# First full version of an edge-weighted GNN message layer with residual and layer norm: gather, per-edge MLP, one-hot scatter, fold, normalisation, in raw engine blocks

A Trainium2 kernel in raw Bass, reviewed for correctness before it was run.

## The reference

~~~python
import numpy as np
import jax
import jax.numpy as jnp
def _softmax(x, axis=-1):
    return jax.nn.softmax(x, axis=axis)
def _gelu(x):
    return jax.nn.gelu(x, approximate=True)
def _silu(x):
    return jax.nn.silu(x)
def _sigmoid(x):
    return jax.nn.sigmoid(x)
def _layernorm(x, axis=-1, eps=1e-05):
    m = jnp.mean(x, axis=axis, keepdims=True)
    v = jnp.var(x, axis=axis, keepdims=True)
    return (x - m) / jnp.sqrt(v + eps)
def _scatter_add(tgt, idx, src, axis=0):
    return tgt.at[idx].add(src)
def _segment_sum(src, seg, n):
    return jax.ops.segment_sum(src, seg, n)
kernel_name = 'mk_gnn_resnorm_d1_gnn_r8_656762'
def setup_inputs(seed: int=0):
    np.random.seed(seed)
    _w = jnp.asarray
    def _rec_inputs():
        import jax
        import jax.numpy as jnp
        _gk = jax.random.key(seed)
        x = -0.0005121 + 1.001 * jax.random.normal(jax.random.fold_in(_gk, 1), (12500, 32), jnp.float32)
        src = jax.random.randint(jax.random.fold_in(_gk, 2), (400000,), 0, 12500, jnp.int32)
        dst = jnp.minimum((12500 * jax.random.uniform(jax.random.fold_in(_gk, 3), (400000,)) ** 2.0).astype(jnp.int32), 99999)
        _o = jnp.argsort(dst, stable=True)
        src = src[_o]
        dst = dst[_o]
        edge_attr_32 = 0.000216709 + 1.00012 * jax.random.normal(jax.random.fold_in(_gk, 11), (400000, 32), jnp.float32)
        edge_attr_4 = 0.000714719 + 1.00021 * jax.random.normal(jax.random.fold_in(_gk, 12), (400000, 4), jnp.float32)
        return (x, src, dst, edge_attr_32, edge_attr_4)
    x, src, dst, edge_attr_32, edge_attr_4 = _rec_inputs()
    def _L0_gnn_setup():
        import jax, jax.numpy as jnp
        import numpy as np
        MUL = 8
        N_NODES = 12500
        N_EDGES = 100000
        EDGE_DIM = 32
        MLP_DIM = 64
        W_NUMEL = 4 * MUL * MUL
        ALPHA = 0.25
        C110 = 1.0 / np.sqrt(3.0)
        SI_SCALE = 1.0 / np.sqrt(MUL)
        key = jax.random.key(seed)
        ks = jax.random.split(key, 10)
        node_attr = jax.random.normal(ks[0], (N_NODES, 4 * MUL), dtype=jnp.float32)
        edge_index = jax.random.randint(ks[1], (2, N_EDGES), 0, N_NODES, dtype=jnp.int64)
        edge_sh = jax.random.normal(ks[2], (N_EDGES, 4), dtype=jnp.float32)
        edge_feat = jax.random.normal(ks[3], (N_EDGES, EDGE_DIM), dtype=jnp.float32)
        W1 = jax.random.normal(ks[4], (EDGE_DIM, MLP_DIM), dtype=jnp.float32) / np.sqrt(EDGE_DIM)
        b1 = jnp.zeros((MLP_DIM,), dtype=jnp.float32)
        W2 = jax.random.normal(ks[5], (MLP_DIM, W_NUMEL), dtype=jnp.float32) / np.sqrt(MLP_DIM)
        b2 = jnp.zeros((W_NUMEL,), dtype=jnp.float32)
        si_w0 = jax.random.normal(ks[6], (MUL, MUL), dtype=jnp.float32)
        si_w1 = jax.random.normal(ks[7], (MUL, MUL), dtype=jnp.float32)
        return {'node_attr': node_attr, 'edge_index': edge_index, 'edge_sh': edge_sh, 'edge_feat': edge_feat, 'W1': W1, 'b1': b1, 'W2': W2, 'b2': b2, 'si_w0': si_w0, 'si_w1': si_w1}
    _L0_gnn_all = _L0_gnn_setup()
    _L0_gnn_in = {k: v for k, v in _L0_gnn_all.items() if k in ('W1', 'b1', 'W2', 'b2', 'si_w0', 'si_w1')}
    del _L0_gnn_all
    return {'x': x, 'src': src, 'dst': dst, 'edge_attr_32': edge_attr_32, 'edge_attr_4': edge_attr_4, 'L0_gnn_W1': _L0_gnn_in['W1'], 'L0_gnn_b1': _L0_gnn_in['b1'], 'L0_gnn_W2': _L0_gnn_in['W2'], 'L0_gnn_b2': _L0_gnn_in['b2'], 'L0_gnn_si_w0': _L0_gnn_in['si_w0'], 'L0_gnn_si_w1': _L0_gnn_in['si_w1']}
def reference(x, src, dst, edge_attr_32, edge_attr_4, L0_gnn_W1, L0_gnn_b1, L0_gnn_W2, L0_gnn_b2, L0_gnn_si_w0, L0_gnn_si_w1):
    import jax
    import jax.numpy as jnp
    def _L0_gnn_ref(node_attr, edge_index, edge_sh, edge_feat, W1, b1, W2, b2, si_w0, si_w1):
        import jax, jax.numpy as jnp
        import numpy as np
        MUL = 8
        N_NODES = 12500
        N_EDGES = 100000
        EDGE_DIM = 32
        MLP_DIM = 64
        W_NUMEL = 4 * MUL * MUL
        ALPHA = 0.25
        C110 = 1.0 / np.sqrt(3.0)
        SI_SCALE = 1.0 / np.sqrt(MUL)
        n = node_attr.shape[0]
        e = edge_sh.shape[0]
        h = jax.nn.relu(edge_feat @ W1 + b1)
        w = (h @ W2 + b2).reshape(e, 4, MUL, MUL)
        w_000, w_011, w_101, w_110 = (w[:, 0], w[:, 1], w[:, 2], w[:, 3])
        s = node_attr[:, :MUL]
        v = node_attr[:, MUL:].reshape(n, MUL, 3)
        src, dst = (edge_index[0], edge_index[1])
        s_e = s[src]
        v_e = v[src]
        sh0 = edge_sh[:, 0]
        sh1 = edge_sh[:, 1:4]
        m0 = ALPHA * (jnp.einsum('ei,eio->eo', s_e * sh0[:, None], w_000) + C110 * jnp.einsum('eim,em,eio->eo', v_e, sh1, w_110))
        m1 = ALPHA * (jnp.einsum('ei,em,eio->eom', s_e, sh1, w_011) + jnp.einsum('eim,eio->eom', v_e * sh0[:, None, None], w_101))
        out0 = jax.ops.segment_sum(m0, dst, num_segments=n)
        out1 = jax.ops.segment_sum(m1.reshape(e, MUL * 3), dst, num_segments=n).reshape(n, MUL, 3)
        out0 = out0 + SI_SCALE * (s @ si_w0)
        out1 = out1 + SI_SCALE * jnp.einsum('nim,io->nom', v, si_w1)
        return jnp.concatenate([out0, out1.reshape(n, MUL * 3)], axis=-1)
    edge_index = jnp.stack([src, dst])
    x = _layernorm(x + _L0_gnn_ref(x, edge_index, edge_attr_4, edge_attr_32, L0_gnn_W1, L0_gnn_b1, L0_gnn_W2, L0_gnn_b2, L0_gnn_si_w0, L0_gnn_si_w1), axis=-1)
    return x
_drawn_inputs = setup_inputs
def setup_inputs(seed=0):
    import zlib
    import numpy as np
    out = dict(_drawn_inputs(seed))
    spreads = {'L0_gnn_b1': (0.0, 0.1), 'L0_gnn_b2': (0.0, 0.1)}
    factors = {}
    for name, (base, spread) in spreads.items():
        noise = np.random.default_rng([zlib.crc32(name.encode()), seed]).standard_normal(out[name].shape)
        drawn = base * np.exp(spread * noise) if base else spread * noise
        out[name] = jnp.asarray(drawn.astype(out[name].dtype))
    for name, factor in factors.items():
        out[name] = (out[name] * factor).astype(out[name].dtype)
    return out
~~~

## The kernel

A first version; none has passed the check yet.

The kernel streams sorted edges in batches of 512. It gathers source rows by indirect DMA, runs the per-edge MLP on TensorE, forms tensor-product messages on VectorE, and scatters each batch into a 64-node window with a one-hot matmul that is added into an SBUF accumulator. A check on the device decides whether every batch fits its window, and otherwise selects a per-edge path. Afterwards ten node steps fold the accumulator with the self-interaction, add the residual and apply layer norm. Ordering is by hand-written semaphores, with a `dve.drain()` on the per-edge path.

~~~python
from contextlib import ExitStack
import concourse.bass as bass
from concourse import mybir
P = 128
F32 = mybir.dt.float32
I32 = mybir.dt.int32
ALU = mybir.AluOpType
ACT = mybir.ActivationFunctionType
AX_X = mybir.AxisListType.X
MUL = 8
TILES = 4
BATCH = TILES * P
UNROLL = 4
LOAD = 2
WINDOW = 64
HALF = MUL // 2 * MUL
NODE_J = 10
NODE_STEP = NODE_J * P
ALPHA = 0.25
EPS = 1e-5
W101, W000, W110, W011, W_ALL = 0, 64, 128, 192, 256
S_COL, ROW = 3 * MUL, 4 * MUL
B_COL = ROW
T_COL = 5 * HALF
MSG = T_COL + 3 * MUL
CHUNK_B = MSG - P
C_EYE, C_IOTA, C_FOLD_A, C_FOLD_B, C_ALL = 0, 128, 192, 224, 256
def at_least(eng, sem, value):
    if not isinstance(value, int) or value > 0:
        eng.wait_ge(sem, value)
def build(nc, x_rows, x_nodes, x_cols, src, dst, dst_first, dst_rows, feat, sh, w1, b1, w2, b2,
          self_in_w, consts, out):
    n_nodes = out.shape[0]
    n_batches = dst_first.shape[1]
    n_iters = n_batches // UNROLL
    n_steps = x_nodes.shape[0] // NODE_STEP
    nodes_pad = n_steps * NODE_STEP
    assert n_batches % UNROLL == 0 and n_iters >= 3 and n_steps >= 2
    assert nodes_pad >= n_nodes + WINDOW
    last_rows = n_nodes - (n_steps - 1) * NODE_STEP
    assert last_rows % NODE_J == 0
    with ExitStack() as ctx:
        def sb(name, shape, dt=F32):
            return ctx.enter_context(nc.sbuf_tensor(name, shape, dt))
        def psum(name, shape):
            return ctx.enter_context(nc.psum_tensor(name, shape, F32))
        def sem(name):
            return ctx.enter_context(nc.semaphore(name))
        cst = sb("cst", [P, C_ALL])
        w1_sb = sb("w1_sb", [32, 64])
        b1_sb = sb("b1_sb", [64, 1])
        w2_sb = sb("w2_sb", [65, W_ALL])
        self_w = sb("self_w", [32, 32])
        self_ws = sb("self_ws", [32, 32])
        zero_row = sb("zero_row", [P, 1])
        one_col = sb("one_col", [P, 1])
        eps_col = sb("eps_col", [P, 1])
        dst_sb = sb("dst_sb", [P, n_batches * TILES], I32)
        first_sb = sb("first_sb", [P, n_batches], I32)
        neg_local = sb("neg_local", [P, n_batches * TILES])
        span = sb("span", [P, 4])
        worst = sb("worst", [1, 2])
        general = sb("general", [1, 1], I32)
        src_slot = [sb(f"src_slot{s}", [P, LOAD * TILES], I32) for s in range(2)]
        feat_slot = [sb(f"feat_slot{s}", [32, LOAD * BATCH]) for s in range(2)]
        sh_slot = [sb(f"sh_slot{s}", [P, LOAD, TILES, 4]) for s in range(2)]
        rows = sb("rows", [P, UNROLL, TILES, ROW])
        hidden = [sb(f"hidden{s}", [65, BATCH]) for s in range(2)]
        inputs = [sb(f"inputs{s}", [P, TILES, ROW + MUL]) for s in range(2)]
        v_sh1 = sb("v_sh1", [P, TILES, 3, MUL])
        prod = sb("prod", [P, TILES, 5, MUL * MUL])
        prod_s = sb("prod_s", [P, TILES, MUL, MUL])
        sum_s = sb("sum_s", [P, TILES, MUL])
        msg = [sb(f"msg{s}", [P, TILES, MSG]) for s in range(2)]
        dist = sb("dist", [P, TILES, WINDOW])
        onehot = [sb(f"onehot{s}", [P, TILES, WINDOW]) for s in range(2)]
        acc = sb("acc", [P, 2, nodes_pad])
        stage = [sb(f"stage{s}", [P, 2, NODE_J, P]) for s in range(2)]
        xc_sb = [sb(f"xc_sb{s}", [32, NODE_STEP]) for s in range(2)]
        xn_sb = [sb(f"xn_sb{s}", [P, NODE_J, ROW]) for s in range(2)]
        res = sb("res", [P, NODE_J, ROW])
        cen = sb("cen", [P, NODE_J, ROW])
        sqr = sb("sqr", [P, NODE_J, ROW])
        mean = sb("mean", [P, 2, NODE_J])
        std = sb("std", [P, 3, NODE_J])
        y_sb = [sb(f"y_sb{s}", [P, NODE_J, ROW]) for s in range(2)]
        hid_ps = [psum(f"hid_ps{s}", [64, BATCH]) for s in range(2)]
        w_ps = [psum(f"w_ps{s}", [P, TILES, W_ALL]) for s in range(2)]
        win_ps = psum("win_ps", [P, 2, 512])
        consts_in = sem("consts_in")
        dst_in = sem("dst_in")
        self_in = sem("self_in")
        src_in = [sem(f"src_in{s}") for s in range(2)]
        feat_in = [sem(f"feat_in{s}") for s in range(2)]
        sh_in = [sem(f"sh_in{s}") for s in range(2)]
        gathered = [sem(f"gathered{u}") for u in range(UNROLL)]
        zeroed = sem("zeroed")
        acc_zeroed = sem("acc_zeroed")
        checked = sem("checked")
        flag_ready = sem("flag_ready")
        viol_ready = sem("viol_ready")
        viol_row = sem("viol_row")
        hid_ready = sem("hid_ready")
        relu_done = sem("relu_done")
        w_ready = sem("w_ready")
        scaled = sem("scaled")
        dist_done = sem("dist_done")
        onehot_ready = sem("onehot_ready")
        v_sh1_done = sem("v_sh1_done")
        prod_v_done = sem("prod_v_done")
        b_done = sem("b_done")
        prod_s_done = sem("prod_s_done")
        prods_done = sem("prods_done")
        sum_s_done = sem("sum_s_done")
        halves_done = sem("halves_done")
        msg_ready = sem("msg_ready")
        scattered = sem("scattered")
        acc_done = sem("acc_done")
        added = sem("added")
        staged = sem("staged")
        nodes_in = [sem(f"nodes_in{s}") for s in range(2)]
        folded = sem("folded")
        norm = sem("norm")
        squared = sem("squared")
        rooted = sem("rooted")
        y_ready = sem("y_ready")
        y_out = [sem(f"y_out{s}") for s in range(2)]
        block = ctx.enter_context(nc.Block())
        def eye(n):
            return cst[:, C_EYE:C_EYE + n]
        iota = cst[:, C_IOTA:C_IOTA + WINDOW]
        def iterations(eng, step):
            step(0, True, False)
            with eng.Fori(1, n_iters - 1) as i:
                step(i, False, False)
            step(n_iters - 1, False, True)
        def node_steps(eng, step):
            with eng.Fori(0, n_steps - 3, 2) as k:
                step(k, 0, False)
                step(k + 1, 1, False)
            step(n_steps - 2, 0, False)
            step(n_steps - 1, 1, True)
        @block.sync
        def _(sp):
            def load_src(k, s):
                w = LOAD * TILES
                sp.dma_start(src_slot[s][:, :], src[:, bass.ds(k * w, w)]).then_inc(src_in[s], 16)
            def load_edges(k, s):
                w = LOAD * BATCH
                sp.dma_start(feat_slot[s][:, :], feat[:, bass.ds(k * w, w)]).then_inc(feat_in[s], 16)
                w = LOAD * TILES * 4
                sp.dma_start(sh_slot[s][:, :, :, :].rearrange("p b t c -> p (b t c)"),
                             sh[:, bass.ds(k * w, w)]).then_inc(sh_in[s], 16)
            load_src(0, 0)
            load_src(1, 1)
            sp.dma_start(dst_sb[:, :], dst).then_inc(dst_in, 16)
            sp.dma_start(first_sb[:, :], dst_first.broadcast_to([P, n_batches])).then_inc(dst_in, 16)
            for to, what in ((cst[:, :], consts), (w1_sb[:, :], w1), (b1_sb[:, :], b1),
                             (w2_sb[0:64, :], w2), (w2_sb[64:65, :], b2)):
                sp.dma_start(to, what).then_inc(consts_in, 16)
            load_edges(0, 0)
            sp.dma_start(self_w[:, :], self_in_w).then_inc(self_in, 16)
            def free_edges(n):
                at_least(sp, hid_ready, n)
                at_least(sp, msg_ready, n)
            def step(i):
                sp.wait_ge(gathered[0], 64 * i + 64)
                sp.wait_ge(gathered[1], 64 * i + 64)
                load_src(2 * i + 2, 0)
                free_edges(4 * i)
                load_edges(2 * i + 1, 1)
                sp.wait_ge(gathered[2], 64 * i + 64)
                sp.wait_ge(gathered[3], 64 * i + 64)
                load_src(2 * i + 3, 1)
                free_edges(4 * i + 2)
                load_edges(2 * i + 2, 0)
            step(0)
            with sp.Fori(1, n_iters - 1) as i:
                step(i)
            free_edges(n_batches - 4)
            load_edges(2 * n_iters - 1, 1)
            def nodes(k, s, last):
                if isinstance(k, int) and k < 2:
                    pass
                elif True:
                    sp.wait_ge(norm, 4 * k - 4)
                    sp.wait_ge(folded, k - 1)
                sp.dma_start(xc_sb[s][:, :], x_cols[:, bass.ds(k * NODE_STEP, NODE_STEP)]).then_inc(nodes_in[s], 16)
                sp.dma_start(xn_sb[s][:, :, :].rearrange("p j c -> p (j c)"),
                             x_nodes[bass.ds(k * NODE_STEP, NODE_STEP), :].rearrange("(p j) c -> p (j c)", p=P)
                             ).then_inc(nodes_in[s], 16)
            def results(k, s, last):
                sp.wait_ge(y_ready, k + 1)
                n = last_rows if last else NODE_STEP
                sp.dma_start(out[bass.ds(k * NODE_STEP, n), :].rearrange("(p j) c -> p (j c)", j=NODE_J),
                             y_sb[s][0:n // NODE_J, :, :].rearrange("p j c -> p (j c)")).then_inc(y_out[s], 16)
            nodes(0, 0, False)
            nodes(1, 1, False)
            with sp.Fori(0, n_steps - 3, 2) as k:
                results(k, 0, False)
                nodes(k + 2, 0, False)
                results(k + 1, 1, False)
                nodes(k + 3, 1, False)
            results(n_steps - 2, 0, False)
            results(n_steps - 1, 1, True)
            sp.wait_ge(y_out[0], 16 * (n_steps // 2))
            sp.wait_ge(y_out[1], 16 * (n_steps // 2))
        @block.gpsimd
        def _(pool):
            def step(i, first, last):
                for u in range(UNROLL):
                    if u % LOAD == 0:
                        pool.wait_ge(src_in[u // LOAD], 16 * i + 16)
                    at_least(pool, scaled, 4 * i + u - 3)
                    at_least(pool, prods_done, 4 * i + u - 3)
                    for t in range(TILES):
                        at = (u % LOAD) * TILES + t
                        pool.indirect_dma_start(
                            out=rows[:, u, t, :], out_offset=None, in_=x_rows,
                            in_offset=bass.IndirectOffsetOnAxis(ap=src_slot[u // LOAD][:, at:at + 1], axis=0),
                        ).then_inc(gathered[u], 16)
            iterations(pool, step)
        @block.tensor
        def _(pe):
            def hidden_layer(i, u):
                i, u = i + u // UNROLL, u % UNROLL
                slot = u // LOAD
                pe.wait_ge(feat_in[slot], 16 * i + 16)
                at_least(pe, relu_done, 4 * i + u - 1)
                at = (u % LOAD) * BATCH
                pe.matmul(hid_ps[u % 2][:, :], w1_sb[:, :], feat_slot[slot][:, at:at + BATCH],
                          start=True, stop=True).then_inc(hid_ready, 1)
            def edge_weights(i, u):
                i, u = i + u // UNROLL, u % UNROLL
                pe.wait_ge(relu_done, 4 * i + u + 1)
                at_least(pe, prods_done, 4 * i + u - 1)
                for t in range(TILES):
                    mm = pe.matmul(w_ps[u % 2][:, t, :], hidden[u % 2][:, t * P:(t + 1) * P],
                                   w2_sb[:, :], start=True, stop=True)
                mm.then_inc(w_ready, 1)
            def scatter(i, u, slow):
                m, hot = msg[u % 2], onehot[u % 2]
                pe.wait_ge(msg_ready, 4 * i + u + 1)
                if slow:
                    at_least(pe, acc_done, 4 * i + u)
                    for t in range(TILES):
                        to = win_ps[:, t // 2, (t % 2) * 256:(t % 2) * 256 + 256]
                        pe.matmul(to[:, 0:P], m[:, t, 0:P], eye(P), start=True, stop=True)
                        mm = pe.matmul(to[0:CHUNK_B, P:2 * P], m[:, t, P:MSG], eye(P), start=True, stop=True)
                    mm.then_inc(scattered, 1)
                    return
                pe.wait_ge(onehot_ready, 4 * i + u + 1)
                at_least(pe, acc_done, 4 * i + u - 1)
                for t in range(TILES):
                    pe.matmul(win_ps[:, u % 2, 0:WINDOW], m[:, t, 0:P], hot[:, t, :],
                              start=(t == 0), stop=(t == TILES - 1))
                for t in range(TILES):
                    mm = pe.matmul(win_ps[0:CHUNK_B, u % 2, WINDOW:2 * WINDOW], m[:, t, P:MSG], hot[:, t, :],
                                   start=(t == 0), stop=(t == TILES - 1))
                mm.then_inc(scattered, 1)
            def edges(slow):
                pe.wait_ge(consts_in, 16 * 5)
                pe.wait_ge(zeroed, 3)
                hidden_layer(0, 0)
                edge_weights(0, 0)
                hidden_layer(0, 1)
                def step(i, first, last):
                    for u in range(UNROLL):
                        if not last or u + 1 < UNROLL:
                            edge_weights(i, u + 1)
                        if not last or u + 2 < UNROLL:
                            hidden_layer(i, u + 2)
                        scatter(i, u, slow)
                iterations(pe, step)
            pe.wait_ge(consts_in, 16 * 5)
            pe.wait_ge(viol_ready, 1)
            pe.matmul(win_ps[0:1, 0, 0:P], span[:, 3:4], eye(P), start=True, stop=True).then_inc(viol_row, 1)
            pe.wait_ge(flag_ready, 1)
            flag = pe.value_load(general[0:1, 0:1], min_val=0, max_val=1)
            with pe.If(flag == 0):
                edges(False)
            with pe.Else():
                edges(True)
            def fold(k, s, last):
                pe.wait_ge(staged, k + 1)
                pe.wait_ge(nodes_in[s], 16 * (k - s) + 32)
                if not (isinstance(k, int) and k < 2):
                    pe.wait_ge(norm, 4 * k - 7)
                for j in range(NODE_J):
                    to = hid_fold[s][:, j, :]
                    pe.matmul(to, stage[s][:, 0, j, :], cst[:, C_FOLD_A:C_FOLD_A + ROW], start=True, stop=False)
                    pe.matmul(to, stage[s][0:CHUNK_B, 1, j, :], cst[0:CHUNK_B, C_FOLD_B:C_FOLD_B + ROW],
                              start=False, stop=False)
                    mm = pe.matmul(to, xc_sb[s][:, j:NODE_STEP:NODE_J], self_ws[:, :], start=False, stop=True)
                mm.then_inc(folded, 1)
            hid_fold = [w_ps[s][:, 0:2, :].rearrange("p t c -> p (t c)")[:, 0:NODE_J * ROW]
                        .rearrange("p (j c) -> p j c", c=ROW) for s in range(2)]
            pe.wait_ge(checked, 6)
            fold(0, 0, False)
            fold(1, 1, False)
            with pe.Fori(2, n_steps - 1, 2) as k:
                fold(k, 0, False)
                fold(k + 1, 1, False)
        @block.scalar
        def _(act):
            act.wait_ge(zeroed, 1)
            act.activation(acc[:, 1, :], zero_row[:, 0:1].broadcast_to([P, nodes_pad]), ACT.Copy).then_inc(acc_zeroed, 1)
            def relu(i, u):
                i, u = i + u // UNROLL, u % UNROLL
                act.wait_ge(hid_ready, 4 * i + u + 1)
                at_least(act, w_ready, 4 * i + u - 1)
                act.activation(hidden[u % 2][0:64, :], hid_ps[u % 2][:, :], ACT.Relu,
                               bias=b1_sb[:, 0:1]).then_inc(relu_done, 1)
            def scale_rows(i, u):
                i, u = i + u // UNROLL, u % UNROLL
                act.wait_ge(gathered[u], 64 * i + 64)
                if u % LOAD == 0:
                    act.wait_ge(sh_in[u // LOAD], 16 * i + 16)
                at_least(act, prods_done, 4 * i + u - 1)
                for t in range(TILES):
                    op = act.activation(inputs[u % 2][:, t, 0:ROW], rows[:, u, t, :], ACT.Copy,
                                        scale=sh_slot[u // LOAD][:, u % LOAD, t, 0:1])
                op.then_inc(scaled, 1)
            def distances(i, u):
                for t in range(TILES):
                    op = act.activation(dist[:, t, :], iota, ACT.Abs,
                                        bias=neg_local[:, bass.ds((4 * i + u) * TILES + t, 1)])
                op.then_inc(dist_done, 1)
            def one_hot(i, u):
                act.wait_ge(dist_done, 4 * i + u + 1)
                at_least(act, scattered, 4 * i + u - 1)
                act.activation(onehot[u % 2][:, :, :], dist[:, :, :], ACT.Relu,
                               bias=one_col[:, 0:1], scale=-1.0).then_inc(onehot_ready, 1)
            def edges(slow):
                act.wait_ge(consts_in, 16 * 5)
                relu(0, 0)
                scale_rows(0, 0)
                def step(i, first, last):
                    for u in range(UNROLL):
                        if not slow:
                            distances(i, u)
                        if not last or u + 1 < UNROLL:
                            relu(i, u + 1)
                            scale_rows(i, u + 1)
                        if not slow:
                            one_hot(i, u)
                iterations(act, step)
            act.wait_ge(flag_ready, 1)
            flag = act.value_load(general[0:1, 0:1], min_val=0, max_val=1)
            with act.If(flag == 0):
                edges(False)
            with act.Else():
                edges(True)
            def stage_nodes(k, s, last):
                if not (isinstance(k, int) and k < 2):
                    act.wait_ge(folded, k - 1)
                act.activation(stage[s][:, :, :, :],
                               acc[:, :, bass.ds(k * NODE_STEP, NODE_STEP)].rearrange("p c (n j) -> p c j n", j=NODE_J),
                               ACT.Copy).then_inc(staged, 1)
            def layer_norm(k, s, last):
                act.wait_ge(norm, 4 * k + 3)
                act.activation(sqr[:, :, :], cen[:, :, :], ACT.Square).then_inc(squared, 1)
                act.wait_ge(norm, 4 * k + 4)
                act.activation(std[:, 1, :], std[:, 0, :], ACT.Sqrt, bias=eps_col[:, 0:1],
                               scale=1.0 / ROW).then_inc(rooted, 1)
            act.wait_ge(acc_done, n_batches)
            stage_nodes(0, 0, False)
            stage_nodes(1, 1, False)
            with act.Fori(0, n_steps - 3, 2) as k:
                layer_norm(k, 0, False)
                stage_nodes(k + 2, 0, False)
                layer_norm(k + 1, 1, False)
                stage_nodes(k + 3, 1, False)
            layer_norm(n_steps - 2, 0, False)
            layer_norm(n_steps - 1, 1, True)
        @block.vector
        def _(dve):
            dve.memset(zero_row[:, :], 0.0).then_inc(zeroed, 1)
            for s in range(2):
                dve.memset(hidden[s][64:65, :], 1.0).then_inc(zeroed, 1)
            dve.memset(one_col[:, :], 1.0).then_inc(zeroed, 1)
            dve.memset(eps_col[:, :], EPS).then_inc(zeroed, 1)
            dve.memset(acc[:, 0, :], 0.0).then_inc(zeroed, 1)
            for b in range(2):
                dve.memset(win_ps[:, b, :], 0.0).then_inc(zeroed, 1)
            dve.wait_ge(dst_in, 32)
            dve.tensor_tensor(neg_local[:, :].rearrange("p (b t) -> p b t", t=TILES),
                              first_sb[:, :].unsqueeze(2).broadcast_to([P, n_batches, TILES]),
                              dst_sb[:, :].rearrange("p (b t) -> p b t", t=TILES),
                              ALU.subtract).then_inc(checked, 1)
            dve.wait_ge(checked, 1)
            dve.tensor_reduce(span[:, 0:1], neg_local[:, :], AX_X, ALU.max).then_inc(checked, 1)
            dve.tensor_reduce(span[:, 1:2], neg_local[:, :], AX_X, ALU.min).then_inc(checked, 1)
            dve.wait_ge(checked, 3)
            dve.tensor_scalar(span[:, 2:3], span[:, 1:2], -1.0, float(1 - WINDOW), ALU.mult, ALU.add).then_inc(checked, 1)
            dve.wait_ge(checked, 4)
            dve.wait_ge(zeroed, 8)
            dve.tensor_tensor(span[:, 3:4], span[:, 0:1], span[:, 2:3], ALU.max).then_inc(viol_ready, 1)
            dve.wait_ge(viol_row, 1)
            dve.tensor_reduce(worst[:, 0:1], win_ps[0:1, 0, 0:P], AX_X, ALU.max).then_inc(checked, 1)
            dve.wait_ge(checked, 5)
            dve.tensor_scalar(general[:, :], worst[:, 0:1], 0.0, None, ALU.is_gt).then_inc(flag_ready, 1)
            dve.wait_ge(self_in, 16)
            dve.tensor_scalar(self_ws[:, :], self_w[:, :], float(MUL) ** -0.5, None, ALU.mult).then_inc(checked, 1)
            def messages(i, u):
                g = 4 * i + u
                shv = sh_slot[u // LOAD][:, u % LOAD, :, :]
                r, y, w, m = rows[:, u, :, :], inputs[u % 2], w_ps[u % 2], msg[u % 2]
                dve.wait_ge(gathered[u], 64 * i + 64)
                if u % LOAD == 0:
                    dve.wait_ge(sh_in[u // LOAD], 16 * i + 16)
                dve.tensor_tensor(v_sh1[:, :, :, :], r[:, :, 0:S_COL].rearrange("p t (m i) -> p t m i", m=3),
                                  shv[:, :, 1:4].unsqueeze(3).broadcast_to([P, TILES, 3, MUL]),
                                  ALU.mult).then_inc(v_sh1_done, 1)
                dve.wait_ge(w_ready, g + 1)
                dve.tensor_tensor(prod_s[:, :, :, :],
                                  w[:, :, W011:W_ALL].rearrange("p t (i o) -> p t i o", o=MUL),
                                  r[:, :, S_COL:ROW].unsqueeze(3).broadcast_to([P, TILES, MUL, MUL]),
                                  ALU.mult).then_inc(prod_s_done, 1)
                dve.wait_ge(v_sh1_done, g + 1)
                dve.tensor_reduce(y[:, :, B_COL:B_COL + MUL], v_sh1[:, :, :, :].rearrange("p t m i -> p t i m"),
                                  AX_X, ALU.add).then_inc(b_done, 1)
                dve.wait_ge(scaled, g + 1)
                dve.tensor_tensor(
                    prod[:, :, 0:3, :].rearrange("p t m (i o) -> p t m i o", o=MUL),
                    w[:, :, W101:W000].rearrange("p t (i o) -> p t i o", o=MUL).unsqueeze(2)
                    .broadcast_to([P, TILES, 3, MUL, MUL]),
                    y[:, :, 0:S_COL].rearrange("p t (m i) -> p t m i", m=3).unsqueeze(4)
                    .broadcast_to([P, TILES, 3, MUL, MUL]), ALU.mult).then_inc(prod_v_done, 1)
                dve.wait_ge(b_done, g + 1)
                dve.tensor_tensor(
                    prod[:, :, 3:5, :].rearrange("p t b (i o) -> p t (b i) o", o=MUL),
                    w[:, :, W000:W011].rearrange("p t (i o) -> p t i o", o=MUL),
                    y[:, :, S_COL:ROW + MUL].unsqueeze(3).broadcast_to([P, TILES, 2 * MUL, MUL]),
                    ALU.mult).then_inc(prods_done, 1)
                dve.wait_ge(prod_s_done, g + 1)
                dve.tensor_reduce(sum_s[:, :, :], prod_s[:, :, :, :].rearrange("p t i o -> p t o i"),
                                  AX_X, ALU.add).then_inc(sum_s_done, 1)
                dve.wait_ge(prod_v_done, g + 1)
                dve.wait_ge(prods_done, g + 1)
                at_least(dve, scattered, g - 1)
                dve.tensor_tensor(m[:, :, 0:T_COL].rearrange("p t (b c) -> p t b c", c=HALF),
                                  prod[:, :, :, 0:HALF], prod[:, :, :, HALF:2 * HALF],
                                  ALU.add).then_inc(halves_done, 1)
                dve.wait_ge(sum_s_done, g + 1)
                dve.tensor_tensor(m[:, :, T_COL:MSG].rearrange("p t (m o) -> p t m o", m=3),
                                  sum_s[:, :, :].unsqueeze(2).broadcast_to([P, TILES, 3, MUL]),
                                  shv[:, :, 1:4].unsqueeze(3).broadcast_to([P, TILES, 3, MUL]),
                                  ALU.mult).then_inc(msg_ready, 1)
            def accumulate(i, u, slow):
                g = 4 * i + u
                if slow:
                    dve.wait_ge(scattered, g + 1)
                    for t in range(TILES):
                        col = (t % 2) * 256
                        with dve.Fori(0, P) as e:
                            node = dve.value_load(dst_rows[:, bass.ds(g * BATCH + t * P + e, 1)],
                                                  min_val=0, max_val=n_nodes - 1)
                            to = acc[:, :, bass.ds(node, 1)]
                            column = win_ps[:, t // 2, bass.ds(e + col, P + 1)][:, 0:P + 1:P].unsqueeze(2)
                            dve.tensor_tensor(to, to, column, ALU.add)
                            dve.drain()
                    dve.sem_inc(acc_done, 1)
                    return
                node = dve.value_load(first_sb[0:1, bass.ds(g, 1)], min_val=0, max_val=n_nodes - 1)
                dve.wait_ge(scattered, g + 1)
                to = acc[:, :, bass.ds(node, WINDOW)]
                dve.tensor_tensor(to, to, win_ps[:, u % 2, 0:2 * WINDOW].rearrange("p (c n) -> p c n", c=2),
                                  ALU.add).then_inc(acc_done, 1)
            def edges(slow):
                dve.wait_ge(acc_zeroed, 1)
                def step(i, first, last):
                    for u in range(UNROLL):
                        messages(i, u)
                        if not first or u > 0:
                            if not slow:
                                at_least(dve, acc_done, 4 * i + u - 1)
                            accumulate(i, u - 1, slow)
                iterations(dve, step)
                if not slow:
                    dve.wait_ge(acc_done, n_batches - 1)
                accumulate(n_iters - 1, UNROLL - 1, slow)
            flag = dve.value_load(general[0:1, 0:1], min_val=0, max_val=1)
            with dve.If(flag == 0):
                edges(False)
            with dve.Else():
                edges(True)
            def layer_norm(k, s, last):
                ps = w_ps[s][:, 0:2, :].rearrange("p t c -> p (t c)")[:, 0:NODE_J * ROW].rearrange("p (j c) -> p j c", c=ROW)
                dve.wait_ge(nodes_in[s], 16 * (k - s) + 32)
                dve.wait_ge(folded, k + 1)
                dve.tensor_tensor(res[:, :, :], ps, xn_sb[s][:, :, :], ALU.add).then_inc(norm, 1)
                dve.wait_ge(norm, 4 * k + 1)
                dve.tensor_reduce(mean[:, 0, :], res[:, :, :], AX_X, ALU.add).then_inc(norm, 1)
                dve.wait_ge(norm, 4 * k + 2)
                dve.scalar_tensor_tensor(out=cen[:, :, :], in0=mean[:, 0, :].unsqueeze(2).broadcast_to([P, NODE_J, ROW]),
                                         scalar=-1.0 / ROW, in1=res[:, :, :], op0=ALU.mult,
                                         op1=ALU.add).then_inc(norm, 1)
                dve.wait_ge(squared, k + 1)
                dve.tensor_reduce(std[:, 0, :], sqr[:, :, :], AX_X, ALU.add).then_inc(norm, 1)
                dve.wait_ge(rooted, k + 1)
                dve.reciprocal(std[:, 2, :], std[:, 1, :]).then_inc(checked, 1)
                dve.wait_ge(checked, k + 7)
                if not (isinstance(k, int) and k < 2):
                    dve.wait_ge(y_out[s], 8 * (k - s))
                dve.tensor_tensor(y_sb[s][:, :, :], cen[:, :, :],
                                  std[:, 2, :].unsqueeze(2).broadcast_to([P, NODE_J, ROW]),
                                  ALU.mult).then_inc(y_ready, 1)
            layer_norm(0, 0, False)
            layer_norm(1, 1, False)
            with dve.Fori(2, n_steps - 1, 2) as k:
                layer_norm(k, 0, False)
                layer_norm(k + 1, 1, False)
def constants():
    import numpy as np
    c = np.zeros((P, C_ALL), np.float32)
    c[:, C_EYE:C_EYE + P] = np.eye(P, dtype=np.float32)
    c[:, C_IOTA:C_IOTA + WINDOW] = np.arange(WINDOW, dtype=np.float32)
    c110 = 1.0 / np.sqrt(3.0)
    for o in range(MUL):
        for part in range(MUL // 2):
            for m in range(3):
                c[m * HALF + part * MUL + o, C_FOLD_A + MUL + 3 * o + m] = ALPHA
            c[3 * HALF + part * MUL + o, C_FOLD_A + o] = ALPHA
            c[part * MUL + o, C_FOLD_B + o] = ALPHA * c110
        for m in range(3):
            c[HALF + m * MUL + o, C_FOLD_B + MUL + 3 * o + m] = ALPHA
    return c
def layouts(x, src, dst, edge_attr_32, edge_attr_4, L0_gnn_W1, L0_gnn_b1, L0_gnn_W2, L0_gnn_b2,
            L0_gnn_si_w0, L0_gnn_si_w1):
    import numpy as np
    x, src, dst, feat, sh = (np.asarray(a) for a in (x, src, dst, edge_attr_32, edge_attr_4))
    n, e = x.shape[0], src.shape[0]
    per = BATCH * UNROLL
    pad = -e % per
    batches = (e + pad) // BATCH
    steps = -(-(n + WINDOW) // NODE_STEP)
    steps += steps % 2
    src = np.pad(src, (0, pad), mode="edge")
    dst = np.pad(dst, (0, pad), mode="edge")
    feat = np.pad(feat, ((0, pad), (0, 0)))
    sh = np.pad(sh, ((0, pad), (0, 0)))
    x_rows = np.concatenate([x[:, 8:].reshape(n, 8, 3).transpose(0, 2, 1).reshape(n, 24), x[:, :8]], axis=1)
    more = steps * NODE_STEP - n
    w2 = np.asarray(L0_gnn_W2).reshape(64, 4, 64)[:, [2, 0, 3, 1]].reshape(64, 256)
    b2 = np.asarray(L0_gnn_b2).reshape(1, 4, 64)[:, [2, 0, 3, 1]].reshape(1, 256)
    self_w = np.zeros((32, 32), x.dtype)
    self_w[24:, :8] = np.asarray(L0_gnn_si_w0)
    for m in range(3):
        self_w[8 * m:8 * m + 8, 8 + m::3] = np.asarray(L0_gnn_si_w1)
    return {
        "x_rows": x_rows,
        "x_nodes": np.pad(x, ((0, more), (0, 0))),
        "x_cols": np.pad(x_rows, ((0, more), (0, 0))).T,
        "src": src.reshape(batches * TILES, P).T,
        "dst": dst.reshape(batches * TILES, P).T,
        "dst_first": dst[::BATCH].reshape(1, batches),
        "dst_rows": dst.reshape(1, -1),
        "feat": feat.T,
        "sh": sh.reshape(batches * TILES, P, 4).transpose(1, 0, 2).reshape(P, -1),
        "w1": np.asarray(L0_gnn_W1),
        "b1": np.asarray(L0_gnn_b1).reshape(64, 1),
        "w2": w2,
        "b2": b2,
        "self_in_w": self_w,
        "consts": constants(),
    }
def kernel(**inputs):
    import numpy as np
    import concourse.bacc as bacc
    from concourse.bass_utils import run_bass_kernel_spmd
    nc = bacc.Bacc("TRN2", target_bir_lowering=False, num_devices=1)
    arrays = {k: np.ascontiguousarray(a) for k, a in layouts(**inputs).items()}
    args = {k: nc.dram_tensor(f"{k}_dram", a.shape, mybir.dt.from_np(a.dtype), kind="ExternalInput").ap()
            for k, a in arrays.items()}
    out = nc.dram_tensor("out_dram", inputs["x"].shape, F32, kind="ExternalOutput").ap()
    build(nc, out=out, **args)
    r = run_bass_kernel_spmd(nc, [{f"{k}_dram": a for k, a in arrays.items()}], core_ids=[0])
    return r.results[0]["out_dram"]
~~~

## The check

The check is the build for the chip, then a run in the instruction-level simulator with its race detector on. The run must end, and the outputs must be finite and agree with the reference within bounds. The ways it can end:

A. it passes
B. a data race: two accesses to the same memory (SBUF, PSUM or DRAM) that nothing orders, a PSUM bank conflict among them
C. a semaphore race: a wait that different increments can meet, or an increment or clear that is not ordered with a wait and can change what the wait sees
D. deadlock or hang: instructions wait on each other for ever, whether the build finds the cycle, the simulator stops, or the run times out
E. NaN or inf turns up in an output or on the way
F. wrong values: finite, but they differ from the reference by more than the check allows
G. a read of memory that was never written or still holds another tile's data, or an access out of bounds
H. the build refuses the kernel: no space, an operand or instruction that the hardware rules do not allow, or a check of the builder such as low-precision accumulation
I. the chip stops the program with an error

## The review, before the run

Sizes. Padding gives 784 batches, 196 iterations, 10 node steps, `nodes_pad` = 12800 and `last_rows` = 980. SBUF comes to about 204,600 bytes per partition against roughly 212,900 usable, 102,400 of them `acc`. PSUM is 2 + 4 + 2 banks, exactly 8.

Path taken. Near the last node there are about 16 edges per node, so 512 edges span about 32 nodes and the flag should be 0. The slow branch must still build, including a DRAM `value_load` and a nested `Fori`.

Edge buffers:
- `rows[u]` is regathered after `scaled` and `prods_done` reach 4i+u-3, which is batch g-4. Safe, given in-order completion on VectorE for the earlier `prod_s` read.
- `src_slot`: the reload follows 64i+64 on both gather semaphores. Safe.
- `feat_slot` and `sh_slot`: `free_edges(4i)` and `free_edges(4i+2)` cover the previous chunk. ACT's read is covered because `msg_ready` follows the `scaled` wait.
- `hid_ps`, `hidden`, `w_ps`, `inputs`, `onehot`, `msg` and `win_ps` each wait on batch g-2. PE and its reader are in different banks.
- `accumulate` waits for `acc_done` to cover all earlier batches, so overlapping windows are ordered.
- `prod`, `sum_s`, `dist`, `cen` and `std[:, 2]` are rewritten on the engine that last read them, with no wait. This is write-after-read on a FIFO engine and should be safe.

PSUM bits. Chunk B's `start` clears quadrants 0 and 1 only after chunk A's group is finished. Partitions 56 to 127 of columns 64 to 127 keep the zero from the memset, so `acc[:, 1]` stays finite.

Deadlock. PE issues weights g+1, hidden g+2, then scatter g. VectorE does messages g, then accumulate g-1. ACT's `one_hot(g)` needs only scatter g-2. No cycle found.

Node phase. `norm` counts four per step and `checked` reaches k+7. `nodes_in` needs 16(k-s)+32, and `y_out` needs 8(k-s), ending at 80. The loops cover k = 0..7 plus 8 and 9, and 2..9 on PE and VectorE. All agree.

Layout and numerics. The weight order [2,0,3,1] matches W101, W000, W110, W011. The fold matrices, the node index p*10+j and the self weights agree with the reference. Padded edges have zero `sh`, so they add nothing. Variance is the centred sum over 32 plus eps.

Shapes. `prod_v` has four free dimensions as written. Each operand merges to at most three, so this is a modest build risk.

Least trusted place: the branch flag on VectorE. It is written by `dve.tensor_scalar(general[:, :], worst[:, 0:1], 0.0, None, ALU.is_gt).then_inc(flag_ready, 1)`. PE and ACT both execute `wait_ge(flag_ready, 1)` before their `value_load(general...)`.

VectorE does not. After the write it executes only `dve.wait_ge(self_in, 16)`, which a DMA meets, and an unrelated `tensor_scalar` into `self_ws`. Then it runs `flag = dve.value_load(general[0:1, 0:1], min_val=0, max_val=1)`. Its last wait on its own work is `dve.wait_ge(checked, 5)`, which precedes the write. Neither `flag_ready` nor `checked` at 6 is awaited, and there is no drain.

The load fills a sequencer register, while the compare runs in the engine's datapath. The Trainium skill's PSUM page says the sequencer waits only for earlier instructions to be dispatched, not completed. Its VectorE page says a same-engine read-after-write needs a semaphore. The file follows that rule at its other same-engine dependences on the fast path, such as `dve.wait_ge(checked, 1)` after `neg_local`.

This write and read of `general` therefore have nothing ordering them. A stale read could also fall outside 0..1 or send VectorE down a different branch from PE and ACT. The race should be reported first, early in the run. The remaining doubt is whether the detector counts a register load as ordered behind its own engine. `dve.wait_ge(flag_ready, 1)` before the load would close it.

Chances: A 0.25, B 0.52, C 0.03, D 0.03, E 0.01, F 0.03, G 0.04, H 0.08, I 0.01.

Forecast: B.

## The result

The version failed with a data race.

~~~text
RaceCondition: Single-core race (core 0)
READ(general) without proper synchronization with prior op WRITE(general) which is DVE instruction #15, but this READ is only synchronized with DVE instructions through #14.
Prior Instruction I-1686 : DVE TensorScalarPtr wait:S[checked]>=5 out=[dt.int32@general_set:[[1, 1], [1, 1]]] in=[dt.float32@worst_set:[[2, 1], [1, 1]], 0] op0=AluOpType.is_gt reverse0=False op1=AluOpType.bypass reverse1=False apply_transpose=False is_tensor_scalar_addr=False is_scalar_tensor_tensor=False is_tensor_tensor_scan=False negate_second_output=False  update:S[flag_ready]++1
Current Instruction I-1690 : DVE TensorLoad out=[R[DVE_tmp_load_general_1689]] in=[dt.int32@general_set:[[1, 1], [1, 1]]] 
~~~

## The repair

A later version passed the same check. Against the failing version:

~~~diff
--- before.py
+++ after.py
@@ -322,6 +322,7 @@
                                         scale=sh_slot[u // LOAD][:, u % LOAD, t, 0:1])
                 op.then_inc(scaled, 1)
             def distances(i, u):
+                at_least(act, onehot_ready, 4 * i + u)
                 for t in range(TILES):
                     op = act.activation(dist[:, t, :], iota, ACT.Abs,
                                         bias=neg_local[:, bass.ds((4 * i + u) * TILES + t, 1)])
@@ -337,10 +338,12 @@
                 scale_rows(0, 0)
                 def step(i, first, last):
                     for u in range(UNROLL):
+                        more = not last or u + 1 < UNROLL
+                        if more:
+                            relu(i, u + 1)
                         if not slow:
                             distances(i, u)
-                        if not last or u + 1 < UNROLL:
-                            relu(i, u + 1)
+                        if more:
                             scale_rows(i, u + 1)
                         if not slow:
                             one_hot(i, u)
@@ -406,6 +409,7 @@
                 g = 4 * i + u
                 shv = sh_slot[u // LOAD][:, u % LOAD, :, :]
                 r, y, w, m = rows[:, u, :, :], inputs[u % 2], w_ps[u % 2], msg[u % 2]
+                at_least(dve, msg_ready, g)
                 dve.wait_ge(gathered[u], 64 * i + 64)
                 if u % LOAD == 0:
                     dve.wait_ge(sh_in[u // LOAD], 16 * i + 16)
@@ -480,6 +484,7 @@
                 if not slow:
                     dve.wait_ge(acc_done, n_batches - 1)
                 accumulate(n_iters - 1, UNROLL - 1, slow)
+            dve.wait_ge(flag_ready, 1)
             flag = dve.value_load(general[0:1, 0:1], min_val=0, max_val=1)
             with dve.If(flag == 0):
                 edges(False)
~~~

## Which parts matter

Each of these was run through the same check:

- the repair without its part at lines 340 to 343 (from `if not slow:`) of the failing version: passed the check
- the repair without its part at lines 409 to 409 (from `dve.wait_ge(gathered[u], 64 * i + 64)`) of the failing version: passed the check
- only the part of the repair at lines 483 to 483 (from `flag = dve.value_load(general[0:1, 0:1], min_val=0, max_val=1)`) of the failing version: failed with a data race ("RaceCondition: Single-core race (core 0) / WRITE(dist) without proper synchronization with prior op READ(dist) which is Activation instruction #16, but this WRITE is only synchronized with Activation instructions through #10. / Prior Instruction I-1138 : ACT Activation wait:S[dist_done]>=1 out=[dt.float32@onehot0_set:[[256, 128], [1, 256]]] in=[dt.float32@dist_set:[[256, 128], [1, 256]], dt.float32@one_col_set:[[1, 128], [1, 1]], -1, 0] func=ActivationFunctionType.Relu  update:S[onehot_ready]++1")
- the repair without its part at lines 325 to 325 (from `for t in range(TILES):`) of the failing version: failed with a data race ("RaceCondition: Single-core race (core 0) / WRITE(dist) without proper synchronization with prior op READ(dist) which is Activation instruction #16, but this WRITE is only synchronized with Activation instructions through #11. / Prior Instruction I-1138 : ACT Activation wait:S[dist_done]>=1 out=[dt.float32@onehot0_set:[[256, 128], [1, 256]]] in=[dt.float32@dist_set:[[256, 128], [1, 256]], dt.float32@one_col_set:[[1, 128], [1, 1]], -1, 0] func=ActivationFunctionType.Relu  update:S[onehot_ready]++1")
- only the part of the repair at lines 325 to 325 (from `for t in range(TILES):`) of the failing version: failed with a data race, as before
- only the part of the repair at lines 340 to 343 (from `if not slow:`) of the failing version: failed with a data race, as before

## Why

**The fault.** VectorE reads a register from bytes that it wrote itself, with no wait between the write and the read. The write is `dve.tensor_scalar(general[:, :], worst[:, 0:1], 0.0, None, ALU.is_gt).then_inc(flag_ready, 1)`. The read is `flag = dve.value_load(general[0:1, 0:1], min_val=0, max_val=1)` in the vector block.

**The arithmetic of the message.** In program order VectorE issues eight memsets (1 to 8), the `neg_local` subtract (9), the two `span` reductions (10, 11), the `span[:, 2:3]` scalar op (12), the `span[:, 3:4]` maximum (13), the `worst` reduction (14) and the write of `general` (15).

`checked` reaches 5 through instruction 14, and `dve.wait_ge(checked, 5)` is the last wait on VectorE's own work before the load. That wait gives "only synchronized with DVE instructions through #14". The later `dve.wait_ge(self_in, 16)` is met by a DMA. The next `tensor_scalar` raises `checked` to 6, but VectorE does not wait for that before the load. PE and ACT both wait on `flag_ready` before they load.

**A second race behind it.** With only the part at line 483, the check stops on `dist`. ACT's activations are the `acc` clear (1), `relu(0, 0)` (2), `scale_rows(0, 0)` (3 to 6), the four `distances` of batch 0 (7 to 10), `relu` (11) and `scale_rows` (12 to 15) of batch 1, and `one_hot` of batch 0 (16). This count fits the message if the flag's register load is not numbered.

The unordered write is then `distances` of batch 1, which follows `one_hot` directly in `step`. ACT's newest wait on itself is `dist_done` at 1, raised by instruction 10. When the reorder is in but the part at line 325 is out, `relu` moves ahead of `distances`. Their last instruction becomes 11, and that run's message says #11.

**What the repair does.** `dve.wait_ge(flag_ready, 1)` waits for the increment of the write itself. `at_least(act, onehot_ready, 4 * i + u)` waits for the increment of the activation that read `dist` for the previous batch. Both set the missing order, so they are real synchronisation and not a way to silence the checker. Neither can block for ever, because each increment comes earlier on the same engine. The runs that left out the part at line 325, alone or with other parts, and those that left out the part at line 483 together with other parts, ended in a race; leaving out line 483 alone was not run.

**What has nothing to do with it.**
- The move of `relu` at lines 340 to 343 can be left out and the check passes.
- `at_least(dve, msg_ready, g)` at line 409 can also be left out. `prod` and `sum_s` are rewritten only after `dve.wait_ge(v_sh1_done, g + 1)`. That semaphore is raised by a VectorE instruction issued after the previous batch's readers, and the check took it as covering them.

Leaving out just these two together was not run.

**Not settled.** The `dist` run stops inside the branch without `slow`, so ACT took that branch there. Nothing printed exercises the slow branch in the simulator.

## On a chip

The `general` race could do harm: the skill's VectorE page reports stale reads after a write on the same engine without a semaphore, and a wrong flag would send VectorE down another branch than PE and ACT and give wrong sums. The page's cases are datapath reads and one intervening VectorE op removed them; here one such op stands between, and nothing shown measures a register load. For `dist`, nothing shown says that a later ScalarE write can overtake an earlier read.

## The review in hindsight

The forecast was right in letter and place. The deciding step was to set VectorE's load beside those of PE and ACT, see that only VectorE lacked the wait, and find that "Its last wait on its own work is `dve.wait_ge(checked, 5)`, which precedes the write." The tool's #15 and #14 say the same, and the proposed `dve.wait_ge(flag_ready, 1)` is the line in the repair.

There is one real flaw. The review cleared a group of buffers in one stroke: "`prod`, `sum_s`, `dist`, `cen` and `std[:, 2]` are rewritten on the engine that last read them, with no wait. This is write-after-read on a FIFO engine and should be safe." It assumed that the check takes engine order as enough. The line 483 run shows that it does not, and `dist` failed there.

The code separates the cases. VectorE's buffers do have a later wait before the rewrite: `dve.wait_ge(v_sh1_done, g + 1)` for `prod` and `sum_s`, and the `norm` waits for `cen` and `std[:, 2]`. On ACT, `one_hot` of one batch is followed at once by `distances` of the next, with no wait between them. Listing, for each of the five, the last wait before the rewrite would have shown `dist` as the odd one.

## What to carry to other kernels

In hand-synchronised kernels, check a register load from SBUF like any other read: the engine that wrote the flag also needs a wait that covers that write, or an explicit drain, before it loads it. For a single-buffered temporary, find the wait that stands between its last read and its next write even when both are on one engine; this check reported such a rewrite on ScalarE. This check took a wait on a later VectorE instruction as covering the earlier ones, which is why some VectorE buffers needed no wait of their own here. The first race reported can hide another, so go on reading past it.
